# A change to a kernel

A Trainium2 kernel in raw Bass. Each change is traced through the code before it is run; then its result is given, and at the end why.

## The inputs

The reference program's inputs, by name, type and shape:

~~~text
L0_attn_x: float32 [2, 2048, 256]
L0_attn_Wq: float32 [256, 256]
L0_attn_Wk: float32 [256, 256]
L0_attn_Wv: float32 [256, 256]
L0_attn_Wg: float32 [256, 256]
L0_attn_Wo: float32 [256, 256]
L0_attn_Wb: float32 [256, 16]
L0_attn_Wa: float32 [256, 16]
L0_attn_dt_bias: float32 [16]
L0_attn_A_log: float32 [16]
L0_attn_norm_w: float32 [16]
L0_ffn_w_gate: int32 [768, 256]
L0_ffn_w_up: int32 [768, 256]
L0_ffn_w_down: int32 [256, 768]
L1_attn_Lambda_real: float32 [128]
L1_attn_Lambda_imag: float32 [128]
L1_attn_C_real: float32 [256, 128]
L1_attn_C_imag: float32 [256, 128]
L1_attn_param_D: float32 [256]
L1_attn_gamma: float32 [256]
L1_attn_beta: float32 [256]
L1_ffn_weights: float32 [256, 256]
L1_ffn_scale: float32 [256]
L1_ffn_bias: float32 [256]
~~~

## The kernel

This version passes the check below. Parts that the changes do not touch are left out, as marked.

~~~python
from contextlib import ExitStack
import concourse.bass as bass
from concourse import mybir
F32 = mybir.dt.float32
F32R = mybir.dt.float32r
I32 = mybir.dt.int32
ALU = mybir.AluOpType
ACT = mybir.ActivationFunctionType
AX_X = mybir.AxisListType.X
P = 128
DM = 256
KD = DM // P
HID = 768
MH = HID // P
NH, HD = 16, 16
G2 = NH * HD // P
BLK = 4
NT = 32
TB = 16
NBLK = NT // BLK
NG = NT * NH
CPG = 16
NLOAD = DM // CPG
TWO_PI_A = 6.28125
TWO_PI_B = 6.283185307179586 - 6.28125
N_CONST = 5 * P + 3 * 32 + 2 + 4 + 4
RSQRT_GUESS = 1597463007.0
ROUND = 12582912.0
# ... lines 29 to 32 left out
        self.eng, self.sem, self.n = eng, sem, 0
    def seq(self, ins):
        ins.then_inc(self.sem, 1)
        self.n += 1
        self.eng.wait_ge(self.sem, self.n)
# ... lines 38 to 43 left out
def rows_of(ap):
    return ap.rearrange("(k p) n -> p k n", p=P)
def all_rows(ap, n):
    return bass.AP(tensor=ap.tensor, offset=0, ap=[[0, P], [1, n]])
def rsqrt_start(v, own, val, y, t, src, times, eps):
    own.seq(v.tensor_scalar(val, src, times, eps, ALU.mult, ALU.add))
    own.seq(v.tensor_scalar(t.bitcast(I32), val.bitcast(I32), 1, None, ALU.logical_shift_right))
def rsqrt_dve(v, own, dst, val, y, t):
    for to in (y, y, dst):
        own.seq(v.tensor_tensor(t, y, y, ALU.mult))
        own.seq(v.scalar_tensor_tensor(out=t, in0=t, scalar=-0.5, in1=val, op0=ALU.mult, op1=ALU.mult))
        own.seq(v.scalar_tensor_tensor(out=to, in0=t, scalar=1.5, in1=y, op0=ALU.add, op1=ALU.mult))
def rsqrt_pool(g, own, dst, val, y, t):
    for to in (y, y, dst):
        own.seq(g.tensor_tensor(t, y, y, ALU.mult))
        own.seq(g.tensor_tensor(t, t, val, ALU.mult))
        own.seq(g.tensor_scalar(t, t, -0.5, 1.5, ALU.mult, ALU.add))
# ... lines 61 to 64 left out
def build(nc, io):
    ctx = ExitStack()
    with ctx:
        def sem(name):
            return ctx.enter_context(nc.semaphore(name))
        def sb(name, cols, dt=F32):
            return ctx.enter_context(nc.sbuf_tensor(name, [P, cols], dt))
        B = Box()
        B.io = io
        B.nc = nc
        B.psum = ctx.enter_context(nc.psum_tensor("psum", [P, 4096], F32))[:]
        B.bank = [B.psum[:, 512 * i:512 * i + 512] for i in range(8)]
        B.X_sb = sb("X", NT * DM)
        B.X = B.X_sb[:].rearrange("p (t d) -> p t d", t=NT)
        B.stats = sb("ln_stats", 6 * BLK)
        B.mean_var = sb("ln_mean_var", 2 * NT)
        B.MV = B.mean_var[:].rearrange("p (t two) -> p t two", two=2)
        B.rstd = sb("ln_rstd", NT)
        B.newton = sb("newton", 3 * NT)
        B.consts = sb("consts", N_CONST)
        c = B.consts
        B.ident, B.upto, B.after, B.head_diag, B.flip = (c[:, i * P:(i + 1) * P] for i in range(5))
        B.seen, B.unseen = c[:, 5 * P:5 * P + 32], c[:, 5 * P + 32:5 * P + 64]
        B.parity, B.block_rows = c[:, 5 * P + 64:5 * P + 66], c[:, 5 * P + 66:5 * P + 70]
        B.pair_diag, B.minus_rows = c[:, 5 * P + 70:5 * P + 102], c[:, 5 * P + 102:5 * P + 106]
        B.ident_sb, B.unseen_sb = sb("ident_r", P), sb("unseen_r", 32)
        B.ident_r, B.unseen_r = B.ident_sb[:].bitcast(F32R), B.unseen_sb[:].bitcast(F32R)
        B.w_gate = sb("w_gate", KD * HID)
        B.w_up = sb("w_up", KD * HID)
        B.w_down = sb("w_down", MH * DM)
        B.w_bin = sb("w_bin", KD * DM)
        B.pow_re = sb("pow_re", P + 1)
        B.pow_im = sb("pow_im", P + 1)
        B.neg_pow_im = sb("neg_pow_im", P + 1)
        B.into_re = sb("into_re", P)
        B.into_im = sb("into_im", P)
        B.C_re = sb("C_re", DM)
        B.C_im = sb("C_im", DM)
        B.step_im_neg = sb("step_im_neg", 1)
        B.taps_dram = nc.dram_tensor("taps_scratch", (DM, 2 * P), F32, kind="Internal")
        B.P_dram = nc.dram_tensor("within_scratch", (NT, 65536), F32, kind="Internal")
        B.T_dram = nc.dram_tensor("inverse_scratch", (NT, 65536), F32, kind="Internal")
        S = Box()
        S.phase = sem("phase_end")
        S.dve, S.pool, S.act = sem("dve_own"), sem("pool_own"), sem("act_own")
# ... lines 110 to 115 stand in the diff
        block = ctx.enter_context(nc.Block())
        plan = (("start", 0), ("ffn", 0), ("gates", 0), ("delta", 0), ("ffn", 1), ("binary", 0), ("space", 0), ("binary", 1))
        made = {}
        def phase_memory(kind, shape, within=None):
            mem = ExitStack()
            def take(name, cols):
                return mem.enter_context(nc.sbuf_tensor(f"{kind}_{name}", [P, cols], F32))[:]
# ... lines 123 to 130 left out
        both = phase_memory("both", shared_memory)
# ... lines 132 to 138 left out
        B.X2, B.MV2, B.rows = made["late"].X2, made["late"].MV2, made["late"].rows
        B.bias_parts, B.thirty_second = made["late"].bias_parts, made["late"].thirty_second
# ... lines 141 to 146 left out
        def tensor(eng):
            steps = {"start": start_tensor, "ffn": ffn_tensor, "gates": gates_tensor, "delta": delta_tensor, "binary": binary_tensor,
                     "space": space_tensor}
            for n, (kind, run) in enumerate(plan):
                steps[kind](eng, B, made[kind], S, run)
                phase_end(eng, n)
        def scalar(eng):
# ... lines 154 to 156 left out
            for n, (kind, run) in enumerate(plan):
                steps[kind](eng, own, B, made[kind], S, run)
                phase_end(eng, n)
        def vector(eng):
# ... lines 161 to 163 left out
            for n, (kind, run) in enumerate(plan):
                steps[kind](eng, own, B, made[kind], S, run)
                phase_end(eng, n)
        def gpsimd(eng):
# ... lines 168 to 170 left out
            for n, (kind, run) in enumerate(plan):
                steps[kind](eng, own, B, made[kind], S, run)
                phase_end(eng, n)
        def sync(eng):
            steps = {"start": start_sync, "gates": gates_sync, "delta": delta_sync, "binary": binary_sync, "space": space_sync}
            for n, (kind, run) in enumerate(plan):
# ... lines 177 to 183 left out
        block.gpsimd(gpsimd)
        block.sync(sync)
def start_sems(S, sem):
# ... lines 187 to 202 stand in the diff
    for b in range(NBLK):
# ... lines 204 to 310 stand in the diff
    own.seq(v.bn_aggr(MV[:, t, :], s))
def norm_factors(v, own, B, MV):
    val, y, t = (B.newton[:, k * NT:(k + 1) * NT] for k in range(3))
    rsqrt_start(v, own, val, y, t, MV[:, :, 1], 1.0, 1e-5)
    own.seq(v.tensor_scalar(y.bitcast(I32), t.bitcast(I32), -1.0, RSQRT_GUESS, ALU.mult, ALU.add))
    rsqrt_dve(v, own, B.rstd[:], val, y, t)
def normalize(v, B, dst, X, MV, t):
    return v.tensor_scalar(dst, X[:, t, :], MV[:, t, 0:1], B.rstd[:, t:t + 1], ALU.subtract, ALU.mult)
def ffn_sems(S, sem):
    S.xn, S.xt_ps, S.xt_hi, S.xt_lo = sem("f_xn"), sem("f_xt_ps"), sem("f_xt_hi"), sem("f_xt_lo")
    S.gate_mm, S.up_mm, S.silu = sem("f_gate_mm"), sem("f_up_mm"), sem("f_silu")
    S.hid, S.hid_hi, S.hid_lo = sem("f_hid"), sem("f_hid_hi"), sem("f_hid_lo")
    S.out_mm, S.x_new = sem("f_out_mm"), sem("f_x_new")
def ffn_memory(M, take):
    M.xn = take("xn", BLK * DM)
    M.XT = [[[take(f"XT{s}{hl}{k}", 512) for k in range(KD)] for hl in range(2)] for s in range(2)]
    M.H = [[take(f"H{s}{hl}", MH * 512) for hl in range(2)] for s in range(2)]
    M.silu = [take(f"silu{i}", 512) for i in range(3)]
    M.hid = [take(f"hid{i}", 512) for i in range(3)]
def turn_block(pe, B, S, xn, b, count):
    n = count + b
    pe.wait_ge(S.xn, n + 1)
    for k in range(KD):
        if n > 0:
            pe.wait_ge(S.xt_lo, 2 * (n - 1) + k + 1)
        for j in range(BLK):
            i = pe.transpose(B.bank[4 + k][:, j * P:(j + 1) * P], xn[:, j * DM + k * P:j * DM + (k + 1) * P], B.ident)
        i.then_inc(S.xt_ps, 1)
def ffn_order(gate_up, prep, down):
    prep(0)
    for b in range(NBLK):
        for m in range(MH):
# ... lines 343 to 348 left out
def ffn_tensor(pe, B, M, S, run):
    blocks = 0 if run == 0 else NBLK
    base, tiles = MH * blocks, BLK * blocks
    def prep(b):
        turn_block(pe, B, S, M.xn, b, blocks)
    def gate_up(b, m):
        n = MH * b + m
# ... lines 356 to 359 left out
        for w, bank, done in ((B.w_gate, B.bank[n % 2], S.gate_mm), (B.w_up, B.bank[2 + n % 2], S.up_mm)):
            if w is B.w_up and n >= 2:
                pe.wait_ge(S.hid, base + n - 1)
            for k in range(KD):
# ... lines 364 to 367 left out
    def down(b):
        pe.wait_ge(S.hid_lo, base + MH * b + MH)
        for j in range(BLK):
# ... lines 371 to 374 left out
            for m in range(MH):
                for hl in range(2):
                    i = pe.matmul(o, M.H[b % 2][hl][:, m * 512 + j * P:m * 512 + (j + 1) * P].bitcast(F32R),
                                  B.w_down[:, m * DM:(m + 1) * DM].bitcast(F32R), start=(m == 0 and hl == 0),
                                  stop=(m == MH - 1 and hl == 1))
            i.then_inc(S.out_mm, 1)
    ffn_order(gate_up, prep, down)
def ffn_scalar(a, own, B, M, S, run):
    blocks = 0 if run == 0 else NBLK
    base = MH * blocks
    def prep(b):
        for k in range(KD):
            a.wait_ge(S.xt_ps, 2 * (blocks + b) + k + 1)
            if b >= 2:
                a.wait_ge(S.up_mm, base + MH * (b - 1))
            a.activation(M.XT[b % 2][0][k].bitcast(F32R), B.bank[4 + k][:], ACT.Copy).then_inc(S.xt_hi, 1)
    def gate_up(b, m):
        n = MH * b + m
# ... lines 393 to 395 left out
        a.activation(M.silu[n % 3], B.bank[n % 2][:], ACT.Silu, scale=1.0 / 127.0).then_inc(S.silu, 1)
# ... lines 397 to 399 left out
def ffn_vector(v, own, B, M, S, run):
    blocks = 0 if run == 0 else NBLK
    base, tiles = MH * blocks, BLK * blocks
    norm_factors(v, own, B, B.MV)
    def prep(b):
# ... lines 405 to 410 left out
        for k in range(KD):
            v.wait_ge(S.xt_hi, 2 * n + k + 1)
            v.tensor_tensor(M.XT[b % 2][1][k].bitcast(F32R), B.bank[4 + k][:], M.XT[b % 2][0][k], ALU.subtract).then_inc(S.xt_lo, 1)
# ... lines 414 to 424 left out
    def down(b):
        for j in range(BLK):
            t = BLK * b + j
            v.wait_ge(S.out_mm, tiles + t + 1)
            v.scalar_tensor_tensor(out=B.X[:, t, :], in0=B.bank[6 + t % 2][:, 0:DM], scalar=0.5 / (127.0 * 127.0),
                                   in1=B.X[:, t, :], op0=ALU.mult, op1=ALU.add).then_inc(S.x_new, 1)
# ... lines 431 to 433 left out
def ffn_gpsimd(g, own, B, M, S, run):
# ... lines 435 to 438 left out
    def gate_up(b, m):
# ... lines 440 to 442 left out
        g.tensor_tensor(lo.bitcast(F32R), M.hid[n % 3], hi, ALU.subtract).then_inc(S.hid_lo, 1)
# ... lines 444 to 447 left out
    S.b_xn, S.b_xt_ps, S.b_xt, S.b_mm = sem("b_xn"), sem("b_xt_ps"), sem("b_xt"), sem("b_mm")
    S.b_clip, S.b_x, S.b_weights, S.rows_in = sem("b_clip"), sem("b_x"), sem("b_weights"), sem("rows_in")
    S.moved = [sem(f"moved{b}") for b in range(NBLK)]
def late_memory(M, take):
    M.X2 = take("X", NT * DM).rearrange("p (t d) -> p t d", t=NT)
    M.MV2 = take("mean_var", 2 * NT).rearrange("p (t two) -> p t two", two=2)
    M.rows = [take(f"{n}_row", DM) for n in ("scale", "bias", "gamma", "beta")]
    M.bias_parts, M.thirty_second = take("bias_parts", DM), take("thirty_second", P)
def binary_memory(M, take):
    M.xn = [take(f"xn{i}", BLK * DM) for i in range(2)]
    M.XT = [[take(f"XT{s}{k}", 512) for k in range(KD)] for s in range(3)]
    M.Y = [take(f"Y{i}", 2 * DM) for i in range(4)]
def binary_tensor(pe, B, M, S, run):
    blocks, pairs = run * NBLK, run * NT // 2
    def turn(b):
        pe.wait_ge(S.b_xn, blocks + b + 1)
        for k in range(KD):
            if blocks + b > 0:
                pe.wait_ge(S.b_xt, 2 * (blocks + b - 1) + k + 1)
            for j in range(BLK):
                i = pe.transpose(B.bank[4 + k][:, j * P:(j + 1) * P], M.xn[b % 2][:, j * DM + k * P:j * DM + (k + 1) * P], B.ident)
            i.then_inc(S.b_xt_ps, 1)
    def project(b):
        pe.wait_ge(S.b_xt, 2 * (blocks + b) + 2)
        pe.wait_ge(S.b_weights, 1)
        for h in range(2):
# ... lines 474 to 480 left out
            for j in range(2):
                for k in range(KD):
                    i = pe.matmul(o[:, j * DM:(j + 1) * DM], M.XT[b % 3][k][:, (2 * h + j) * P:(2 * h + j + 1) * P],
                                  B.w_bin[:, k * DM:(k + 1) * DM], start=False, stop=(k == KD - 1), skip_group_check=True)
# ... lines 485 to 491 left out
def binary_scalar(a, own, B, M, S, run):
    blocks, pairs = run * NBLK, run * NT // 2
    for b in range(NBLK):
        for k in range(KD):
# ... lines 496 to 498 left out
            a.activation(M.XT[b % 3][k], B.bank[4 + k][:], ACT.Copy).then_inc(S.b_xt, 1)
def binary_vector(v, own, B, M, S, run):
    blocks, pairs = run * NBLK, run * NT // 2
# ... lines 502 to 508 left out
    def weights():
        scale_row, bias_row = B.rows[0], B.rows[1]
        parts = B.bias_parts.bitcast(F32R)
        v.tensor_scalar(B.thirty_second[0:64, :].bitcast(F32R), B.ident[0:64, :], 0.0, 1.0 / 32, ALU.mult, ALU.add)
        v.wait_ge(S.rows_in, 64)
        for k in range(KD):
            w = B.w_bin[:, k * DM:(k + 1) * DM]
# ... lines 516 to 518 left out
        v.tensor_tensor(parts[32:64, :], bias_row[32:64, :], B.bias_parts[32:64, :], ALU.subtract).then_inc(S.b_weights, 1)
# ... lines 520 to 543 left out
def binary_gpsimd(g, own, B, M, S, run):
    pairs = run * NT // 2
    X = B.X if run == 0 else B.X2
    for p in range(NT // 2):
        g.wait_ge(S.b_clip, pairs + p + 1)
        x = X[:, 2 * p:2 * p + 2, :]
        g.tensor_tensor(x, M.Y[p % 4].rearrange("p (j n) -> p j n", j=2), x, ALU.add).then_inc(S.b_x, 1)
def binary_sync(e, B, M, S, run):
    pairs = run * NT // 2
    if run == 0:
        for r, name in zip(B.rows, ("scale", "bias", "gamma", "beta")):
            e.dma_start(r, all_rows(B.io[name], DM)).then_inc(S.rows_in, 16)
# ... lines 556 to 561 left out
                    e.dma_start(B.X2[to:to + 32, t:t + 2, :], src).then_inc(S.moved[b], 16)
        return
    out = B.io["out"].rearrange("(t p) d -> p t d", p=P)
# ... lines 565 to 570 stand in the diff
    S.w_in, S.wo_in, S.vec_in = sem("d_w_in"), sem("d_wo_in"), sem("d_vec_in")
    S.a_xn, S.a_xt_ps, S.a_xt, S.a_logit = sem("a_xn"), sem("a_xt_ps"), sem("a_xt"), sem("a_logit")
    S.a_expb, S.a_neg, S.a_exp1, S.a_plus = sem("a_expb"), sem("a_neg"), sem("a_exp1"), sem("a_plus")
    S.a_ln, S.a_decay, S.a_cum, S.a_sum = sem("a_ln"), sem("a_decay"), sem("a_cum"), sem("a_sum")
    S.a_sums, S.a_last = sem("a_sums"), sem("a_last")
def shared_memory(M, take):
    M.w_in = take("w_in", KD * (QKVG + 2 * NH)).rearrange("p (k n) -> p k n", k=KD)
    M.w_out = take("w_out", KD * DM)
    M.beta, M.adec, M.eg, M.ekd = (take(n, NG) for n in ("beta", "adec", "eg", "ekd"))
    M.egl = take("egl", NT * 8)
def gates_memory(M, take):
    M.vec = take("vec", 2 * NH + 1)
    M.dt_row, M.A_row, M.nw_col = M.vec[:, 0:NH], M.vec[:, NH:2 * NH], M.vec[:, 2 * NH:]
    M.hexp = take("hexp", G2 * P)
# ... lines 585 to 590 stand in the diff
        e.dma_start(M.w_in[:, :, o:o + c], rows_of(io[name])).then_inc(S.w_in, 16)
    e.dma_start(M.dt_row, all_rows(io["dt_bias"], NH)).then_inc(S.vec_in, 16)
# ... lines 593 to 599 stand in the diff
    for b in range(NBLK):
        pe.wait_ge(S.a_xn, b + 1)
        for k in range(KD):
            if b > 0:
                pe.wait_ge(S.a_xt, 2 * (b - 1) + k + 1)
            for j in range(BLK):
                i = pe.transpose(bank[k][:, j * P:(j + 1) * P], M.xn[:, j * DM + k * P:j * DM + (k + 1) * P], B.ident)
            i.then_inc(S.a_xt_ps, 1)
        pe.wait_ge(S.a_xt, 2 * b + 2)
        for j in range(BLK):
            t = BLK * b + j
            o = bank[4 + t // 16][:, (t % 16) * 32:(t % 16) * 32 + 32]
# ... lines 612 to 617 stand in the diff
    for t in range(NT):
        i = pe.matmul(bank[2][0:NH, 4 * t:4 * t + 4], M.adec[:, t * NH:(t + 1) * NH], B.block_rows, start=True, stop=True)
    i.then_inc(S.a_sum, 1)
# ... lines 621 to 625 left out
def gates_scalar(a, own, B, M, S, run):
    bank = B.bank
    for b in range(NBLK):
        if b > 0:
            a.wait_ge(S.a_logit, b)
# ... lines 631 to 636 stand in the diff
        src = bank[4 + hf][:].rearrange("p (t n) -> p t n", n=32)
        a.activation(dst, src[:, :, 0:NH], ACT.Exp, scale=-1.0).then_inc(S.a_expb, 1)
    a.wait_ge(S.vec_in, 64)
    a.activation(M.A_row, M.A_row, ACT.Exp)
    a.wait_ge(S.a_neg, 1)
    a.activation(M.wk[2], M.wk[2], ACT.Exp, scale=-1.0).then_inc(S.a_exp1, 1)
# ... lines 643 to 645 left out
    a.activation(M.eg, bank[0][:], ACT.Exp)
    a.wait_ge(S.a_cum, 2)
    a.activation(M.ekd, bank[1][:], ACT.Exp)
    a.wait_ge(S.a_sum, 1)
    a.activation(M.sums[0:NH, :], bank[2][0:NH, 0:P], ACT.Copy).then_inc(S.a_sums, 1)
    a.wait_ge(S.a_last, 1)
    a.activation(M.egl.rearrange("p (n g) -> p g n", g=G2), bank[3][:, 0:2 * P].rearrange("p (g n) -> p g n", g=G2), ACT.Exp)
def gates_vector(v, own, B, M, S, run):
    bank, seq = B.bank, own.seq
    norm_factors(v, own, B, B.MV)
    for b in range(NBLK):
        if b > 0:
            v.wait_ge(S.a_xt_ps, 2 * b)
# ... lines 659 to 664 stand in the diff
        dst = w1[:, hf * 256:hf * 256 + 256].rearrange("p (t n) -> p t n", n=NH)
        src = bank[4 + hf][:].rearrange("p (t n) -> p t n", n=32)
        v.wait_ge(S.a_expb, hf + 1)
        seq(v.tensor_tensor(dst, src[:, :, NH:], bcast_mid(M.dt_row, 16), ALU.add))
    seq(v.tensor_scalar(w2, w1, -1.0, None, ALU.mult))
    v.tensor_tensor(w2, w1, w2, ALU.max).then_inc(S.a_neg, 1)
    seq(v.tensor_scalar(w0, w0, 1.0, None, ALU.add))
    v.reciprocal(M.beta, w0)
# ... lines 673 to 675 left out
    v.tensor_scalar(w2, w2, 1.0, None, ALU.add).then_inc(S.a_plus, 1)
    v.wait_ge(S.a_ln, 1)
    seq(v.scalar_tensor_tensor(out=w2, in0=w1, scalar=0.0, in1=w2, op0=ALU.max, op1=ALU.add))
# ... lines 679 to 684 stand in the diff
SLOTS = NT + LAG_OUT + 1
HALF_SOLVE = 30
def delta_sems(S, sem):
    S.p_xn, S.p_xt_ps, S.p_xt, S.p_qk, S.p_vg = sem("p_xn"), sem("p_xt_ps"), sem("p_xt"), sem("p_qk"), sem("p_vg")
    S.p_sq, S.p_guess, S.p_rs, S.p_qn, S.p_kn = sem("p_sq"), sem("p_guess"), sem("p_rs"), sem("p_qn"), sem("p_kn")
    S.p_v, S.p_tanh, S.p_gate = sem("p_v"), sem("p_tanh"), sem("p_gate")
    S.p_kb, S.p_kg, S.p_kd, S.p_qg = sem("p_kb"), sem("p_kg"), sem("p_kd"), sem("p_qg")
    S.f_du, S.f_d, S.f_e, S.f_kq_ps, S.f_kb_ps = sem("f_du"), sem("f_d"), sem("f_e"), sem("f_kq_ps"), sem("f_kb_ps")
    S.f_mv, S.f_kbt, S.f_qgt, S.f_kk, S.f_pt, S.f_at = (sem(n) for n in "f_mv f_kbt f_qgt f_kk f_pt f_at".split())
    S.i_out, S.i_in = [sem("i_out0"), sem("i_out1")], [sem("i_in0"), sem("i_in1")]
    S.i_step, S.i_back = sem("i_step"), [sem("i_back0"), sem("i_back1")]
    S.i_diag = [sem("i_diag0"), sem("i_diag1")]
    S.u_pad, S.u_mm, S.u_ut, S.u_wt = sem("u_pad"), sem("u_mm"), sem("u_ut"), sem("u_wt")
    S.s_ws, S.s_y, S.s_b, S.s_bm, S.s_x = sem("s_ws"), sem("s_y"), sem("s_b"), sem("s_bm"), sem("s_x")
    S.s_wide0, S.s_wide1 = sem("s_wide0"), sem("s_wide1")
    S.s_e0, S.s_1, S.s_e1, S.s_o, S.zero = sem("s_e0"), sem("s_1"), sem("s_e1"), sem("s_o"), sem("zero")
    S.o_sq, S.o_sb, S.o_guess, S.o_rs, S.o_mul, S.o_gate = (sem(n) for n in "o_sq o_sb o_guess o_rs o_mul o_gate".split())
    S.o_t_ps, S.o_t, S.o_w, S.o_x = sem("o_t_ps"), sem("o_t"), sem("o_w"), sem("o_x")
def delta_memory(M, take):
    def some(name, n, cols):
        return [take(f"{name}{i}", cols) for i in range(n)]
    M.xn_t, M.xT_t, M.sq = take("xn_t", DM), take("xT_t", DM), take("sq", 512)
    M.ssq, M.rs, M.rs_work = take("ssq", 32), take("rs", 32), take("rs_work", 96)
    M.Kn, M.Qn, M.Kb, M.Qg = (take(n, DM) for n in ("Kn", "Qn", "Kb", "Qg"))
    M.VK, M.Kd, M.gate = some("VK", 6, 512), some("Kd", 7, DM), some("gate", 8, DM)
    M.DU, M.E, M.KbT, M.MV = take("DU", 512), take("E", 512), take("KbT", DM), take("MV", 1024)
    M.QgT, M.AT, M.PT = some("QgT", 6, DM), some("AT", 6, 512), take("PT", 512)
    M.PR, M.tmp = some("PR", 2, 1024), take("tmp", 256)
    M.T = some("T", 2, NH * P)
    M.pad, M.UT, M.WT = take("pad", 4 * DM), take("UT", DM), some("WT", 4, DM)
    M.S0, M.X1, M.S1, M.E0, M.E1, M.Bm = some("S0", 2, P), take("X1", P), take("S1", P), take("E0", P), take("E1", P), take("Bm", P)
    M.wide = some("wide", 2, 512)
    M.yq = [[take(f"y{i}_block{q}", DM) for q in range(4)] for i in range(2)]
    M.o_sb, M.o_sq, M.oT = take("o_sb", DM), take("o_sq", DM), take("oT", DM)
    M.o_ss, M.o_rs, M.o_work = take("o_ss", NH), take("o_rs", NH), take("o_work", 3 * NH)
# ... lines 720 to 727 left out
def at(stage, t, *more):
    if 0 <= t < NT:
        stage(t, *more)
def delta_sync(e, B, M, S, run):
# ... lines 732 to 757 left out
    for n in range(SLOTS):
        at(within_out, n - LAG_FORM)
        if n % 2 == 0:
            if 0 <= (n - 2) // 2 < NT // 2:
                pair_in((n - 2) // 2)
            if 0 <= (n - 4) // 2 < NT // 2:
                pair_back((n - 4) // 2)
def delta_tensor(pe, B, M, S, run):
    bank = B.bank
    def turn_x(t):
# ... lines 768 to 772 left out
        for k in range(KD):
            i = pe.transpose(bank[7][:, DM + k * P:DM + (k + 1) * P], M.xn_t[:, k * P:(k + 1) * P], B.ident)
# ... lines 775 to 831 left out
    def apply(t):
# ... lines 833 to 838 left out
        else:
            pe.wait_ge(S.f_at, NT)
# ... lines 841 to 946 left out
def delta_scalar(a, own, B, M, S, run):
    bank = B.bank
    def keep_xt(t):
# ... lines 950 to 954 left out
        a.activation(M.xT_t, bank[7][:, DM:], ACT.Copy).then_inc(S.p_xt, 1)
# ... lines 956 to 960 left out
    def keep_v(t):
# ... lines 962 to 964 left out
        a.activation(of_heads(M.VK[t % 6], 0), heads(bank[5][:, 0:DM]), ACT.Copy).then_inc(S.p_v, 1)
    def tanh_g(t):
# ... lines 967 to 969 left out
        a.activation(M.gate[t % 8], bank[5][:, DM:], ACT.Tanh, scale=0.5).then_inc(S.p_tanh, 1)
    def exp_decays(t):
# ... lines 972 to 974 left out
        a.activation(M.E, bank[0][:], ACT.Exp).then_inc(S.f_e, 1)
# ... lines 976 to 984 left out
    def keep_kb(t):
# ... lines 986 to 988 left out
        a.activation(M.KbT, bank[2][:, 0:DM], ACT.Copy).then_inc(S.f_kbt, 1)
    def keep_qg(t):
# ... lines 991 to 993 left out
        a.activation(M.QgT[t % 6], bank[2][:, DM:], ACT.Copy).then_inc(S.f_qgt, 1)
# ... lines 995 to 1007 left out
    def keep_ut(t):
# ... lines 1009 to 1011 left out
        a.activation(M.UT, bank[3][:, 0:DM], ACT.Copy).then_inc(S.u_ut, 1)
# ... lines 1013 to 1044 left out
    def keep_o(t):
# ... lines 1046 to 1051 left out
        a.activation(M.o_sb, bank[5][:, 0:DM], ACT.Copy).then_inc(S.o_sb, 1)
    def keep_ot(t):
# ... lines 1054 to 1056 left out
        a.activation(M.oT, bank[7][:, 0:DM], ACT.Copy).then_inc(S.o_t, 1)
# ... lines 1058 to 1076 left out
def delta_vector(v, own, B, M, S, run):
    bank, seq = B.bank, own.seq
# ... lines 1079 to 1087 left out
    def guess_qk(t):
        val, y, tmp = (M.rs_work[:, k * 32:(k + 1) * 32] for k in range(3))
        rsqrt_start(v, own, val, y, tmp, M.ssq, 1.0, 1e-6)
        v.tensor_scalar(y.bitcast(I32), tmp.bitcast(I32), -1.0, RSQRT_GUESS, ALU.mult, ALU.add).then_inc(S.p_guess, 1)
    def keep_gate(t):
# ... lines 1093 to 1095 left out
        v.scalar_tensor_tensor(out=gate, in0=gate, scalar=1.0, in1=bank[5][:, DM:], op0=ALU.add, op1=ALU.mult).then_inc(S.p_gate, 1)
# ... lines 1097 to 1127 left out
    def solve(n, first, end):
# ... lines 1129 to 1131 left out
        R = M.PR[m % 2]
        R3 = R.rearrange("p (c i) -> p c i", i=SUB)
        for k in range(first, end):
            k += 0 if n % 2 else HALF_SOLVE
            if k == 0:
                v.wait_ge(S.i_in[m % 2], 16 * (m // 2 + 1))
                v.memset(R[:, 0:1024:SUB + 1], 1.0).then_inc(S.i_step, 1)
# ... lines 1139 to 1153 left out
        both = B.psum[:, 3072:4096].rearrange("p (s n) -> p s n", s=2)[:, :, 0:2 * SUB].rearrange("p s (g c) -> p s g c", g=G2)
        v.tensor_tensor(M.Bm.rearrange("p (s g c) -> p s g c", s=2, g=G2), both,
                        B.pair_diag.unsqueeze(1).unsqueeze(1).to_broadcast([P, 2, G2, SUB]), ALU.mult).then_inc(S.s_bm, 1)
    def new_state(t, half):
        v.wait_ge(S.s_bm, 2 * t + half + 1)
        if half == 0:
            v.wait_ge(S.s_e0, t + 1)
            v.tensor_tensor(M.X1, M.E0, M.Bm, ALU.subtract).then_inc(S.s_x, 1)
        else:
# ... lines 1163 to 1165 left out
            v.tensor_tensor(M.S0[(t + 1) % 2], M.E1, M.Bm, ALU.add).then_inc(S.s_x, 1)
# ... lines 1167 to 1169 left out
    def guess_o(t):
        val, y, tmp = (M.o_work[:, k * NH:(k + 1) * NH] for k in range(3))
        rsqrt_start(v, own, val, y, tmp, M.o_ss, 1.0 / HD, 1e-5)
        v.tensor_scalar(y.bitcast(I32), tmp.bitcast(I32), -1.0, RSQRT_GUESS, ALU.mult, ALU.add).then_inc(S.o_guess, 1)
# ... lines 1174 to 1177 left out
    def add_o(t):
        v.wait_ge(S.o_w, t + 1)
        v.tensor_tensor(B.X[:, t, :], bank[7][:, DM:], B.X[:, t, :], ALU.add).then_inc(S.o_x, 1)
# ... lines 1181 to 1217 left out
def delta_gpsimd(g, own, B, M, S, run):
    seq = own.seq
# ... lines 1220 to 1235 left out
    def root_qk(t):
        val, y, tmp = (M.rs_work[:, k * 32:(k + 1) * 32] for k in range(3))
# ... lines 1238 to 1264 left out
    def fade_first(t):
        end = M.egl[:, 8 * t:8 * t + 8]
        if t > 0:
            g.wait_ge(S.s_x, 2 * t)
        g.tensor_tensor(states(M.E0), states(M.S0[t % 2]), bcast_last(end[:, 0:4], SUB), ALU.mult).then_inc(S.s_e0, 1)
    def middle_state(t):
# ... lines 1271 to 1274 left out
        g.tensor_tensor(M.S1, M.E0, M.Bm, ALU.add).then_inc(S.s_1, 1)
    def fade_second(t):
        end = M.egl[:, 8 * t:8 * t + 8]
        g.wait_ge(S.s_1, t + 1)
        g.tensor_tensor(states(M.E1), states(M.S1), bcast_last(end[:, 4:8], SUB), ALU.mult).then_inc(S.s_e1, 1)
    def root_o(t):
        val, y, tmp = (M.o_work[:, k * NH:(k + 1) * NH] for k in range(3))
        g.wait_ge(S.o_guess, t + 1)
        rsqrt_pool(g, own, M.o_rs, val, y, tmp).then_inc(S.o_rs, 1)
# ... lines 1284 to 1301 left out
    S.toep_in = [sem(f"toeplitz_in{i}") for i in range(4)]
    S.n_rstd, S.n_xn, S.n_flip, S.n_gamma, S.n_u = sem("n_rstd"), sem("n_xn"), sem("n_flip"), sem("n_gamma"), sem("n_u")
# ... lines 1304 to 1326 left out
def space_tensor(pe, B, M, S, run):
# ... lines 1328 to 1333 left out
    def into(k):
# ... lines 1335 to 1339 left out
        pe.matmul(bank[2 * (k % 2) + 1][:], B.into_im[:], u, start=True, stop=True).then_inc(S.st_mm, 1)
    def out(k):
# ... lines 1342 to 1347 left out
        pe.matmul(y, B.neg_pow_im[:, 1:P + 1], M.Z[k % 2][1], start=False, stop=True).then_inc(S.st_y, 1)
# ... lines 1349 to 1378 left out
def space_vector(v, own, B, M, S, run):
# ... lines 1380 to 1382 left out
    lam_re, lam_im = B.pow_re[:, P:P + 1], B.pow_im[:, P:P + 1]
    C_re, C_im = bcast_mid(B.C_re[:], 2), bcast_mid(B.C_im[:], 2)
# ... lines 1385 to 1388 left out
    def new_states(k):
# ... lines 1390 to 1401 left out
        v.scalar_tensor_tensor(out=cur[1], in0=prev[0], scalar=lam_im, in1=cur[1], op0=ALU.mult, op1=ALU.add).then_inc(S.st_new, 1)
    def products(k):
# ... lines 1404 to 1408 left out
        v.tensor_tensor(two(M.W[0]), C_im, two(im), ALU.mult).then_inc(S.z_w, 1)
        v.tensor_tensor(two(z[1]), C_re, two(im), ALU.mult)
        v.wait_ge(S.z_w, 2 * k - 1)
        v.tensor_tensor(z[0], z[0], M.W[0], ALU.subtract).then_inc(S.z_re, 1)
        v.tensor_tensor(two(M.W[1]), C_im, two(re), ALU.mult).then_inc(S.z_w, 1)
        v.wait_ge(S.z_w, 2 * k)
        v.tensor_tensor(z[1], z[1], M.W[1], ALU.add).then_inc(S.z_im, 1)
    def add_within(i):
# ... lines 1417 to 1419 left out
        v.tensor_tensor(xv, bank[6 + i % 2][:].rearrange("p (c t) -> p t c", t=NT), xv, ALU.add).then_inc(S.h_x, 1)
        v.wait_ge(S.h_x, i + 1)
    def add_between(k):
        x = both_of(B.X2, k)
        v.wait_ge(S.st_y, k)
        v.tensor_tensor(x, two(bank[4 + k % 2][:]), x, ALU.add).then_inc(S.st_x, 1)
# ... lines 1426 to 1444 left out
def space_gpsimd(g, own, B, M, S, run):
    beta_row = B.rows[3]
    for k in range(TB):
        u = both_of(M.U, k)
        g.wait_ge(S.n_gamma, k + 1)
        g.tensor_tensor(u, u, bcast_mid(beta_row, 2), ALU.add).then_inc(S.n_u, 1)
# ... lines 1451 to 1470 left out
def kernel(_launch=None, **inputs):
# ... lines 1472 to 1476 left out
    B, L, D = x.shape
# ... lines 1478 to 1485 left out
    io = {n: nc.dram_tensor(f"in_{n}", a.shape, mybir.dt.from_np(a.dtype), kind="ExternalInput").ap()
          for n, a in arrays.items()}
    io["out"] = nc.dram_tensor("out", (B * L, D), F32, kind="ExternalOutput").ap()
# ... lines 1489 to 1494 left out
~~~

## The check

Each version is built for the chip and then run in the instruction-level simulator with its race detector on. The run must end, and the outputs must be finite and agree with the reference within bounds. A version can fail by a data race, a semaphore race, a deadlock, NaN or inf, wrong values, a read of memory that it has not written, or a refusal by the build. The simulator fills memory that was never written with NaN and refuses most reads of bytes that still belong to an earlier tile. The race detector takes semaphore waits and drains, with what follows from them, as order. Queue order serves between TensorE's matmuls and transposes, except in the row-tile case below; on another engine it does not order a compute instruction's write after an earlier compute instruction's read, whatever the distance. It also counts as data races, when nothing orders them, two engines on one PSUM bank and 32-partition quadrant, reads included; two matmuls from different row tiles of one tiling mode into one bank and quadrant; and two Pool instructions in which different Q7 cores both read or both write the same 16 partitions, the cores being counted from each operand's start partition. A wait on an engine's compute instruction covers its earlier compute instructions. Most reads of SBUF or PSUM bytes last written under another tensor's name are refused, padding included.

## Change 1, to the kernel above

~~~diff
--- before.py
+++ after.py
@@ -110,6 +110,7 @@
         start_sems(S, sem)
         ffn_sems(S, sem)
         binary_sems(S, sem)
+        taps_sems(S, sem)
         gates_sems(S, sem)
         delta_sems(S, sem)
         space_sems(S, sem)
@@ -187,16 +188,9 @@
     S.consts_in = sem("consts_in")
     S.x_in = [sem(f"x_in{b}") for b in range(NBLK)]
     S.raw_in = [sem(f"raw_in{i}") for i in range(4)]
-    S.lam_in, S.skip_in = sem("lam_in"), sem("skip_in")
-    S.exp_lam, S.angle, S.sines = sem("exp_lam"), sem("angle"), sem("sines")
-    S.pow_ready, S.pow_turn, S.c_ready, S.tap_mm = sem("pow_ready"), sem("pow_turn"), sem("c_ready"), sem("tap_mm")
-    S.taps_ready, S.taps_out = sem("taps_ready"), sem("taps_out")
     S.out = sem("out_done")
 def start_memory(M, take):
     M.raw = [take("raw_gate", KD * HID), take("raw_up", KD * HID), take("raw_down", MH * DM), take("raw_bin", KD * DM)]
-    M.lam, M.Craw, M.work = take("lam", 2), take("Craw", 2 * DM), take("work", 24)
-    M.tmp, M.ctmp = take("tmp", 2 * P), take("ctmp", 2 * DM)
-    M.taps = take("taps", KD * 2 * P).rearrange("p (k n) -> p k n", k=KD)
 def start_sync(e, B, M, S, run):
     io = B.io
     e.dma_start(B.consts[:], io["consts"]).then_inc(S.consts_in, 16)
@@ -204,107 +198,30 @@
         for q in range(4):
             rows = bass.AP(tensor=io["x"].tensor, offset=((q % 2) * 2048 + (q // 2) * 32 + BLK * b * 64) * DM, ap=[[DM, 32], [64 * DM, BLK], [1, DM]])
             e.dma_start(B.X[32 * q:32 * q + 32, BLK * b:BLK * b + BLK, :], rows).then_inc(S.x_in[b], 16)
-    for i, (name, k) in enumerate((("w_gate", KD), ("w_up", KD), ("w_down", MH))):
-        raw = M.raw[i].bitcast(I32).rearrange("p (k n) -> p k n", k=k)
-        e.dma_start(raw, rows_of(io[name])).then_inc(S.raw_in[i], 16)
-    e.dma_start(M.raw[3].rearrange("p (k n) -> p k n", k=KD), rows_of(io["w_bin"])).then_inc(S.raw_in[3], 16)
-    e.dma_start(M.lam[:, 0:1], io["lam_re"].rearrange("(n a) -> n a", a=1)).then_inc(S.lam_in, 16)
-    e.dma_start(M.lam[:, 1:2], io["lam_im"].rearrange("(n a) -> n a", a=1)).then_inc(S.lam_in, 16)
-    e.dma_start(M.Craw[:, 0:DM], io["C_re"]).then_inc(S.lam_in, 16)
-    e.dma_start(M.Craw[:, DM:], io["C_im"]).then_inc(S.lam_in, 16)
-    e.dma_start(M.work[:, 16:18], io["param_D"]).then_inc(S.skip_in, 16)
-    e.wait_ge(S.taps_ready, KD)
-    e.dma_start(B.taps_dram.ap().rearrange("(k p) n -> p k n", p=P), M.taps).then_inc(S.taps_out, 16)
-    e.wait_ge(S.taps_out, 16)
 def start_gpsimd(g, own, B, M, S, run):
     for i, w in enumerate((B.w_gate, B.w_up, B.w_down)):
         g.wait_ge(S.raw_in[i], 16)
         own.seq(g.tensor_copy(w[:].bitcast(F32R), M.raw[i].bitcast(I32)))
 def start_scalar(a, own, B, M, S, run):
-    def col(k):
-        return M.work[:, k:k + 1]
-    a.wait_ge(S.lam_in, 64)
-    own.seq(a.activation(M.work[:, 0:2], M.lam, ACT.Exp))
-    a.activation(col(2), col(0), ACT.Exp, scale=-1.0).then_inc(S.exp_lam, 1)
-    a.wait_ge(S.angle, 1)
-    a.activation(col(5), col(4), ACT.Sin)
-    a.activation(col(6), col(4), ACT.Sin, scale=0.5).then_inc(S.sines, 1)
-    a.wait_ge(S.pow_turn, 1)
-    a.activation(B.into_re[:], B.bank[0][:, 0:P], ACT.Copy)
-    a.activation(B.into_im[:], B.bank[0][:, P:2 * P], ACT.Copy)
+    io = B.io
+    for i, (name, k) in enumerate((("w_gate", KD), ("w_up", KD), ("w_down", MH))):
+        raw = M.raw[i].bitcast(I32).rearrange("p (k n) -> p k n", k=k)
+        a.dma_start(raw, rows_of(io[name])).then_inc(S.raw_in[i], 16)
+    a.dma_start(M.raw[3].rearrange("p (k n) -> p k n", k=KD), rows_of(io["w_bin"])).then_inc(S.raw_in[3], 16)
 def start_tensor(pe, B, M, S, run):
     pe.wait_ge(S.consts_in, 16)
-    pe.wait_ge(S.pow_ready, 1)
-    pe.transpose(B.bank[0][:, 0:P], B.pow_re[:, 0:P], B.ident)
-    pe.transpose(B.bank[0][:, P:2 * P], B.pow_im[:, 0:P], B.ident).then_inc(S.pow_turn, 1)
-    pe.wait_ge(S.c_ready, 1)
-    for k in range(KD):
-        o = B.bank[1 + k][:, 0:P]
-        pe.matmul(o, B.C_re[:, k * P:(k + 1) * P], B.pow_re[:, 0:P], start=True, stop=False)
-        pe.matmul(o, B.C_im[:, k * P:(k + 1) * P], B.neg_pow_im[:, 0:P], start=False, stop=True).then_inc(S.tap_mm, 1)
 def start_vector(v, own, B, M, S, run):
-    seq = own.seq
-    def col(k):
-        return M.work[:, k:k + 1]
     v.wait_ge(S.consts_in, 16)
     v.tensor_copy(B.ident_r, B.ident)
     v.tensor_copy(B.unseen_r, B.unseen)
-    v.wait_ge(S.raw_in[3], 16)
-    seq(v.tensor_scalar(M.raw[3], M.raw[3], 0.0, 2.0, ALU.is_ge, ALU.mult))
-    v.tensor_scalar(B.w_bin[:], M.raw[3], -1.0, None, ALU.add)
-    v.wait_ge(S.exp_lam, 1)
-    seq(v.tensor_scalar(col(3), col(1), 1.0 / (TWO_PI_A + TWO_PI_B), ROUND, ALU.mult, ALU.add))
-    seq(v.tensor_scalar(col(3), col(3), -ROUND, None, ALU.add))
-    seq(v.scalar_tensor_tensor(out=col(4), in0=col(3), scalar=-TWO_PI_A, in1=col(1), op0=ALU.mult, op1=ALU.add))
-    seq(v.scalar_tensor_tensor(out=col(4), in0=col(3), scalar=-TWO_PI_B, in1=col(4), op0=ALU.mult, op1=ALU.add))
-    v.tensor_scalar(col(4), col(4), 3.1415925, -3.1415925, ALU.min, ALU.max).then_inc(S.angle, 1)
-    v.memset(B.pow_re[:, 0:1], 1.0)
-    v.memset(B.pow_im[:, 0:1], 0.0)
-    v.memset(M.taps, 0.0)
-    v.wait_ge(S.sines, 1)
-    seq(v.tensor_tensor(col(7), col(6), col(6), ALU.mult))
-    seq(v.tensor_scalar(col(7), col(7), -2.0, 1.0, ALU.mult, ALU.add))
-    v.tensor_tensor(B.pow_re[:, 1:2], col(7), col(2), ALU.mult)
-    seq(v.tensor_tensor(B.pow_im[:, 1:2], col(5), col(2), ALU.mult))
-    w = 1
-    while w < P:
-        R, I = B.pow_re[:, 1:1 + w], B.pow_im[:, 1:1 + w]
-        br, bi = B.pow_re[:, w:w + 1], B.pow_im[:, w:w + 1]
-        v.tensor_scalar(M.tmp[:, 0:w], I, bi, None, ALU.mult)
-        seq(v.tensor_scalar(M.tmp[:, P:P + w], I, br, None, ALU.mult))
-        v.scalar_tensor_tensor(out=B.pow_re[:, 1 + w:1 + 2 * w], in0=R, scalar=br, in1=M.tmp[:, 0:w], op0=ALU.mult, op1=ALU.subtract)
-        seq(v.scalar_tensor_tensor(out=B.pow_im[:, 1 + w:1 + 2 * w], in0=R, scalar=bi, in1=M.tmp[:, P:P + w], op0=ALU.mult, op1=ALU.add))
-        w *= 2
-    seq(v.tensor_scalar(B.step_im_neg[:], B.pow_im[:, P:P + 1], -1.0, None, ALU.mult))
-    v.tensor_scalar(B.neg_pow_im[:], B.pow_im[:], -1.0, None, ALU.mult).then_inc(S.pow_ready, 1)
-    seq(v.tensor_scalar(col(8), B.pow_re[:, 1:2], -1.0, None, ALU.add))
-    v.tensor_tensor(col(9), col(0), col(0), ALU.mult)
-    seq(v.tensor_tensor(col(10), col(1), col(1), ALU.mult))
-    seq(v.tensor_tensor(col(9), col(9), col(10), ALU.add))
-    seq(v.reciprocal(col(9), col(9)))
-    v.tensor_tensor(col(11), B.pow_im[:, 1:2], col(1), ALU.mult)
-    seq(v.tensor_tensor(col(12), col(8), col(0), ALU.mult))
-    seq(v.tensor_tensor(col(13), col(11), col(12), ALU.subtract))
-    seq(v.tensor_tensor(col(13), col(13), col(9), ALU.mult))
-    v.tensor_tensor(col(11), B.pow_im[:, 1:2], col(0), ALU.mult)
-    seq(v.tensor_tensor(col(12), col(8), col(1), ALU.mult))
-    seq(v.tensor_tensor(col(14), col(11), col(12), ALU.add))
-    seq(v.tensor_tensor(col(14), col(14), col(9), ALU.mult))
-    seq(v.tensor_scalar(col(14), col(14), -1.0, None, ALU.mult))
-    v.tensor_scalar(M.ctmp[:, 0:DM], M.Craw[:, DM:], col(14), None, ALU.mult)
-    seq(v.tensor_scalar(M.ctmp[:, DM:], M.Craw[:, DM:], col(13), None, ALU.mult))
-    seq(v.scalar_tensor_tensor(out=B.C_re[:], in0=M.Craw[:, 0:DM], scalar=col(13), in1=M.ctmp[:, 0:DM], op0=ALU.mult, op1=ALU.subtract))
-    v.scalar_tensor_tensor(out=B.C_im[:], in0=M.Craw[:, 0:DM], scalar=col(14), in1=M.ctmp[:, DM:], op0=ALU.mult, op1=ALU.add).then_inc(S.c_ready, 1)
-    v.wait_ge(S.skip_in, 16)
-    for k in range(KD):
-        v.wait_ge(S.tap_mm, k + 1)
-        seq(v.tensor_copy(M.taps[:, k, P:2 * P], B.bank[1 + k][:, 0:P]))
-        v.tensor_tensor(M.taps[:, k, P:P + 1], M.taps[:, k, P:P + 1], M.work[:, 16 + k:17 + k], ALU.add).then_inc(S.taps_ready, 1)
     for t in range(NT):
         if t % BLK == 0:
             v.wait_ge(S.x_in[t // BLK], 64)
+        if t == NT // 2:
+            v.wait_ge(S.raw_in[3], 16)
+            own.seq(v.tensor_scalar(M.raw[3], M.raw[3], 0.0, 2.0, ALU.is_ge, ALU.mult))
+            v.tensor_scalar(B.w_bin[:], M.raw[3], -1.0, None, ALU.add)
         tile_stats(v, own, B, B.X, B.MV, t)
-    v.wait_ge(S.taps_out, 16)
 def tile_stats(v, own, B, X, MV, t):
     s = B.stats[:, 6 * (t % BLK):6 * (t % BLK) + 6]
     own.seq(v.bn_stats(s, X[:, t, :]))
@@ -565,6 +482,113 @@
     for b in range(NBLK):
         e.wait_ge(S.b_x, pairs + 2 * (b + 1))
         e.dma_start(out[:, BLK * b:BLK * b + BLK, :], B.X2[:, BLK * b:BLK * b + BLK, :]).then_inc(S.out, 16)
+def taps_sems(S, sem):
+    S.lam_in, S.skip_in = sem("lam_in"), sem("skip_in")
+    S.exp_lam, S.angle, S.sines = sem("exp_lam"), sem("angle"), sem("sines")
+    S.pow_ready, S.pow_turn, S.c_ready, S.tap_mm = sem("pow_ready"), sem("pow_turn"), sem("c_ready"), sem("tap_mm")
+    S.taps_ready, S.taps_out = sem("taps_ready"), sem("taps_out")
+def taps_memory(M, take):
+    M.lam, M.Craw, M.work = take("lam", 2), take("Craw", 2 * DM), take("work", 24)
+    M.tmp, M.ctmp = take("tmp", 2 * P), take("ctmp", 2 * DM)
+    M.taps = take("taps", KD * 2 * P).rearrange("p (k n) -> p k n", k=KD)
+def taps_load(e, B, M, S):
+    io = B.io
+    e.dma_start(M.lam[:, 0:1], io["lam_re"].rearrange("(n a) -> n a", a=1)).then_inc(S.lam_in, 16)
+    e.dma_start(M.lam[:, 1:2], io["lam_im"].rearrange("(n a) -> n a", a=1)).then_inc(S.lam_in, 16)
+    e.dma_start(M.Craw[:, 0:DM], io["C_re"]).then_inc(S.lam_in, 16)
+    e.dma_start(M.Craw[:, DM:], io["C_im"]).then_inc(S.lam_in, 16)
+    e.dma_start(M.work[:, 16:18], io["param_D"]).then_inc(S.skip_in, 16)
+def taps_store(e, B, M, S):
+    e.wait_ge(S.taps_ready, KD)
+    e.dma_start(B.taps_dram.ap().rearrange("(k p) n -> p k n", p=P), M.taps).then_inc(S.taps_out, 16)
+    e.wait_ge(S.taps_out, 16)
+def taps_exponents(a, own, M, S):
+    a.wait_ge(S.lam_in, 64)
+    own.seq(a.activation(M.work[:, 0:2], M.lam, ACT.Exp))
+    a.activation(M.work[:, 2:3], M.work[:, 0:1], ACT.Exp, scale=-1.0).then_inc(S.exp_lam, 1)
+def taps_sines(a, M, S):
+    a.wait_ge(S.angle, 1)
+    a.activation(M.work[:, 5:6], M.work[:, 4:5], ACT.Sin)
+    a.activation(M.work[:, 6:7], M.work[:, 4:5], ACT.Sin, scale=0.5).then_inc(S.sines, 1)
+def taps_keep_powers(a, B, S):
+    a.wait_ge(S.pow_turn, 1)
+    a.activation(B.into_re[:], B.bank[6][:, 0:P], ACT.Copy)
+    a.activation(B.into_im[:], B.bank[6][:, P:2 * P], ACT.Copy)
+def taps_turn_powers(pe, B, S):
+    pe.wait_ge(S.pow_ready, 1)
+    pe.transpose(B.bank[6][:, 0:P], B.pow_re[:, 0:P], B.ident)
+    pe.transpose(B.bank[6][:, P:2 * P], B.pow_im[:, 0:P], B.ident).then_inc(S.pow_turn, 1)
+def taps_products(pe, B, S):
+    pe.wait_ge(S.c_ready, 1)
+    for k in range(KD):
+        o = B.bank[(3, 7)[k]][:, 0:P]
+        pe.matmul(o, B.C_re[:, k * P:(k + 1) * P], B.pow_re[:, 0:P], start=True, stop=False)
+        pe.matmul(o, B.C_im[:, k * P:(k + 1) * P], B.neg_pow_im[:, 0:P], start=False, stop=True).then_inc(S.tap_mm, 1)
+def taps_angle(v, own, B, M, S):
+    seq = own.seq
+    def col(k):
+        return M.work[:, k:k + 1]
+    v.wait_ge(S.exp_lam, 1)
+    seq(v.tensor_scalar(col(3), col(1), 1.0 / (TWO_PI_A + TWO_PI_B), ROUND, ALU.mult, ALU.add))
+    seq(v.tensor_scalar(col(3), col(3), -ROUND, None, ALU.add))
+    seq(v.scalar_tensor_tensor(out=col(4), in0=col(3), scalar=-TWO_PI_A, in1=col(1), op0=ALU.mult, op1=ALU.add))
+    seq(v.scalar_tensor_tensor(out=col(4), in0=col(3), scalar=-TWO_PI_B, in1=col(4), op0=ALU.mult, op1=ALU.add))
+    v.tensor_scalar(col(4), col(4), 3.1415925, -3.1415925, ALU.min, ALU.max).then_inc(S.angle, 1)
+    v.memset(B.pow_re[:, 0:1], 1.0)
+    v.memset(B.pow_im[:, 0:1], 0.0)
+    v.memset(M.taps, 0.0)
+def taps_double(v, own, B, M, first, end):
+    seq, w = own.seq, first
+    while w < end:
+        R, I = B.pow_re[:, 1:1 + w], B.pow_im[:, 1:1 + w]
+        br, bi = B.pow_re[:, w:w + 1], B.pow_im[:, w:w + 1]
+        v.tensor_scalar(M.tmp[:, 0:w], I, bi, None, ALU.mult)
+        seq(v.tensor_scalar(M.tmp[:, P:P + w], I, br, None, ALU.mult))
+        v.scalar_tensor_tensor(out=B.pow_re[:, 1 + w:1 + 2 * w], in0=R, scalar=br, in1=M.tmp[:, 0:w], op0=ALU.mult, op1=ALU.subtract)
+        seq(v.scalar_tensor_tensor(out=B.pow_im[:, 1 + w:1 + 2 * w], in0=R, scalar=bi, in1=M.tmp[:, P:P + w], op0=ALU.mult, op1=ALU.add))
+        w *= 2
+def taps_first_powers(v, own, B, M, S):
+    seq = own.seq
+    def col(k):
+        return M.work[:, k:k + 1]
+    v.wait_ge(S.sines, 1)
+    seq(v.tensor_tensor(col(7), col(6), col(6), ALU.mult))
+    seq(v.tensor_scalar(col(7), col(7), -2.0, 1.0, ALU.mult, ALU.add))
+    v.tensor_tensor(B.pow_re[:, 1:2], col(7), col(2), ALU.mult)
+    seq(v.tensor_tensor(B.pow_im[:, 1:2], col(5), col(2), ALU.mult))
+    taps_double(v, own, B, M, 1, 16)
+def taps_last_powers(v, own, B, M, S):
+    taps_double(v, own, B, M, 16, P)
+    own.seq(v.tensor_scalar(B.step_im_neg[:], B.pow_im[:, P:P + 1], -1.0, None, ALU.mult))
+    v.tensor_scalar(B.neg_pow_im[:], B.pow_im[:], -1.0, None, ALU.mult).then_inc(S.pow_ready, 1)
+def taps_weights(v, own, B, M, S):
+    seq = own.seq
+    def col(k):
+        return M.work[:, k:k + 1]
+    seq(v.tensor_scalar(col(8), B.pow_re[:, 1:2], -1.0, None, ALU.add))
+    v.tensor_tensor(col(9), col(0), col(0), ALU.mult)
+    seq(v.tensor_tensor(col(10), col(1), col(1), ALU.mult))
+    seq(v.tensor_tensor(col(9), col(9), col(10), ALU.add))
+    seq(v.reciprocal(col(9), col(9)))
+    v.tensor_tensor(col(11), B.pow_im[:, 1:2], col(1), ALU.mult)
+    seq(v.tensor_tensor(col(12), col(8), col(0), ALU.mult))
+    seq(v.tensor_tensor(col(13), col(11), col(12), ALU.subtract))
+    seq(v.tensor_tensor(col(13), col(13), col(9), ALU.mult))
+    v.tensor_tensor(col(11), B.pow_im[:, 1:2], col(0), ALU.mult)
+    seq(v.tensor_tensor(col(12), col(8), col(1), ALU.mult))
+    seq(v.tensor_tensor(col(14), col(11), col(12), ALU.add))
+    seq(v.tensor_tensor(col(14), col(14), col(9), ALU.mult))
+    seq(v.tensor_scalar(col(14), col(14), -1.0, None, ALU.mult))
+    v.tensor_scalar(M.ctmp[:, 0:DM], M.Craw[:, DM:], col(14), None, ALU.mult)
+    seq(v.tensor_scalar(M.ctmp[:, DM:], M.Craw[:, DM:], col(13), None, ALU.mult))
+    seq(v.scalar_tensor_tensor(out=B.C_re[:], in0=M.Craw[:, 0:DM], scalar=col(13), in1=M.ctmp[:, 0:DM], op0=ALU.mult, op1=ALU.subtract))
+    v.scalar_tensor_tensor(out=B.C_im[:], in0=M.Craw[:, 0:DM], scalar=col(14), in1=M.ctmp[:, DM:], op0=ALU.mult, op1=ALU.add).then_inc(S.c_ready, 1)
+def taps_keep(v, own, B, M, S):
+    v.wait_ge(S.skip_in, 16)
+    for k in range(KD):
+        v.wait_ge(S.tap_mm, k + 1)
+        own.seq(v.tensor_copy(M.taps[:, k, P:2 * P], B.bank[(3, 7)[k]][:, 0:P]))
+        v.tensor_tensor(M.taps[:, k, P:P + 1], M.taps[:, k, P:P + 1], M.work[:, 16 + k:17 + k], ALU.add).then_inc(S.taps_ready, 1)
 QKVG = 4 * DM
 SUB = 32
 def gates_sems(S, sem):
@@ -585,6 +609,7 @@
     M.sums = take("sums", P)
     M.xn, M.XT = take("xn", BLK * DM), [take("XT0", 512), take("XT1", 512)]
     M.wk = [take(f"wk{i}", NG) for i in range(3)]
+    taps_memory(M, take)
 def gates_sync(e, B, M, S, run):
     io = B.io
     for name, o, c in (("Wb", QKVG, NH), ("Wa", QKVG + NH, NH), ("Wq", 0, DM), ("Wk", DM, DM), ("Wv", 2 * DM, DM), ("Wg", 3 * DM, DM)):
@@ -593,7 +618,9 @@
     e.dma_start(M.A_row, all_rows(io["A_log"], NH)).then_inc(S.vec_in, 16)
     e.dma_start(M.nw_col, io["norm_w"]).then_inc(S.vec_in, 16)
     e.dma_start(M.hexp, io["hexp"]).then_inc(S.vec_in, 16)
+    taps_load(e, B, M, S)
     e.dma_start(M.w_out.rearrange("p (k n) -> p k n", k=KD), rows_of(io["Wo"])).then_inc(S.wo_in, 16)
+    taps_store(e, B, M, S)
 def gates_tensor(pe, B, M, S, run):
     bank = B.bank
     pe.wait_ge(S.w_in, 96)
@@ -612,6 +639,10 @@
             for k in range(KD):
                 i = pe.matmul(o, M.XT[k][:, j * P:(j + 1) * P], M.w_in[:, k, QKVG:], start=(k == 0), stop=(k == KD - 1))
         i.then_inc(S.a_logit, 1)
+        if b == 5:
+            taps_turn_powers(pe, B, S)
+        if b == 6:
+            taps_products(pe, B, S)
     pe.wait_ge(S.a_decay, 1)
     pe.matmul(bank[0][:], B.upto, M.adec, start=True, stop=True).then_inc(S.a_cum, 1)
     pe.matmul(bank[1][:], B.after, M.adec, start=True, stop=True).then_inc(S.a_cum, 1)
@@ -631,6 +662,12 @@
         for k in range(KD):
             a.wait_ge(S.a_xt_ps, 2 * b + k + 1)
             a.activation(M.XT[k], bank[k][:], ACT.Copy).then_inc(S.a_xt, 1)
+        if b == 0:
+            taps_exponents(a, own, M, S)
+        if b == 1:
+            taps_sines(a, M, S)
+        if b == 6:
+            taps_keep_powers(a, B, S)
     a.wait_ge(S.a_logit, NBLK)
     for hf in range(2):
         dst = M.wk[0][:, hf * 256:hf * 256 + 256].rearrange("p (t n) -> p t n", n=NH)
@@ -659,6 +696,15 @@
         for j in range(BLK):
             i = normalize(v, B, M.xn[:, j * DM:(j + 1) * DM], B.X, B.MV, BLK * b + j)
         i.then_inc(S.a_xn, 1)
+        if b == 1:
+            taps_angle(v, own, B, M, S)
+        if b == 2:
+            taps_first_powers(v, own, B, M, S)
+        if b == 3:
+            taps_last_powers(v, own, B, M, S)
+        if b == 4:
+            taps_weights(v, own, B, M, S)
+    taps_keep(v, own, B, M, S)
     w0, w1, w2 = M.wk
     v.wait_ge(S.vec_in, 64)
     for hf in range(2):
@@ -679,6 +725,7 @@
     seq(v.tensor_scalar(w2, w2, -1.0, None, ALU.mult))
     v.tensor_tensor(M.adec.rearrange("p (t n) -> p t n", n=NH), w2.rearrange("p (t n) -> p t n", n=NH),
                     bcast_mid(M.A_row, NT), ALU.mult).then_inc(S.a_decay, 1)
+    v.wait_ge(S.taps_out, 16)
 def gates_gpsimd(g, own, B, M, S, run):
     pass
 LAG_FORM, LAG_PAD, LAG_APPLY, LAG_SCAN, LAG_OUT = 1, 4, 5, 6, 7
~~~

### Trace

1. Hunks in order.
   - `build` gains `taps_sems(S, sem)`.
   - `start_sems` and `start_memory` lose the tap semaphores and the tensors `lam, Craw, work, tmp, ctmp, taps`.
   - `start_sync` keeps consts and X. The four raw loads move to the scalar queue.
   - `start_scalar` and `start_tensor` lose their tap arithmetic. `start_vector` converts `w_bin` at t = 16.
   - New `taps_*` functions use bank 6 for the turned powers and banks 3 and 7 for the products.
   - `gates_memory` gains the tap tensors. `gates_sync` gains loads and a store.
   - The gates loops gain calls: tensor at b = 5 and 6, scalar at 0, 1 and 6, vector at 1, 2, 3 and 4. `taps_keep` follows the vector loop, and `v.wait_ge(S.taps_out, 16)` comes at the end.

2. Semaphores. The removed names are exp_lam, angle, sines, pow_ready, pow_turn, c_ready, tap_mm, taps_ready, taps_out, lam_in and skip_in. The same eleven are created in `taps_sems`, so the total is unchanged. Each is used in one phase with run 0 only, so no count needs a base.

3. Start phase, raw loads. `a.dma_start(raw, ...)` is issued from ACT, a plain copy, and both sides are I32 or both F32, so no cast is asked of HWDGE. Pool waits `raw_in[i] >= 16` for i = 0..2 and Vector waits `raw_in[3] >= 16`. Each semaphore carries one DMA. Could a raw load still be landing when ffn takes those bytes? All four are waited for by an engine that then ends its phase, so the phase order carries them. The body of `phase_end` is left out; the new code asks of it nothing beyond ordering one phase's accesses before the next.

4. Start phase, Vector. At t = 16, `x_in[4]` is waited for, then `raw_in[3]`. The in-place `is_ge, mult` runs under `own.seq`, then `w_bin` is written without a wait. Next comes `own.seq(v.bn_stats(...))`, whose wait covers the earlier write. `ident_r` and `unseen_r` are covered in the same way. The last instruction of the phase is the `bn_aggr` under seq. The DMA waits dropped with the removed blocks (`lam_in`, `skip_in`, `taps_out`) guard only the tap work that moved.

5. Does anything between start and gates read the moved results? `pow_re`, `pow_im`, `neg_pow_im`, `into_re/im`, `C_re/im` and `step_im_neg` have no reader in the printed ffn code. Their printed readers are in `space_tensor` and `space_vector`, at plan index 6, after gates at index 2. No reader of `taps_dram` is printed; its `toeplitz_in` semaphores are created beside the space ones.

6. Memory. The tap tensors take 2 + 512 + 24 + 256 + 512 + 512 = 1818 columns, 7272 bytes. Gates had 33 + 256 + 128 + 1024 + 1024 + 1536 = 4001 columns of its own. Delta alone takes T 4096, VK 3072, AT 3072, gate 2048 and PR 2048, already 14336. Gates is therefore not the peak. Names such as `gates_tmp` are new under the prefix, and no duplicate appears among the printed takes.

7. Are the gates tap bytes written under their own names before reads? `lam`, `Craw` and `work[16:18]` come from DMA. Four loads give lam_in 64, which `a.wait_ge(S.lam_in, 64)` takes in full, and skip_in is 16 from one load. `work` columns 0:3 are from scalar, 3:5 from Vector, 5:7 from scalar, 7:15 from Vector. `M.tmp[0:w]` and `[P:P+w]` are written before each use. `M.taps` is memset whole, so the store's left half is zero and not unwritten.

8. Could `taps_load` overwrite live ffn memory? It stands behind the `w_in` and `vec_in` loads in the same function. Those already write phase memory of gates, behind whatever wait the left-out lines of `sync` hold. The new loads need the same order and no stronger one.

9. Deadlock. NBLK = 8, so b = 5 and 6 exist.
   - b = 0: Vector raises a_xn to 1, PE turns (a_xt_ps 2), scalar raises a_xt to 2 and then does the exponents, which need only DMA.
   - b = 1: Vector waits a_xt_ps 2, normalizes, raises a_xn to 2, and only then waits exp_lam. Scalar waits a_logit 1, which PE gives after a_xt 2. It handles block 1 once PE has turned it, then waits for angle. Vector gives angle without needing scalar again.
   - b = 2: Vector needs a_xt_ps 4; PE's block 1 turns need a_xt 1 and 2, already met. Then sines is met.
   - b = 3 gives pow_ready and b = 4 gives c_ready, with only Vector's own waits inside.

10. Later trips. PE at b = 5 waits pow_ready after a_logit 6; Vector passed b = 3 earlier because a_xn 6 was needed. PE at b = 6 waits c_ready, given at Vector's b = 4. Scalar at b = 6 waits pow_turn after its copies raise a_xt to 14; PE gave it at b = 5. Vector at b = 7 waits a_xt_ps 14, from PE's turns at b = 6, then `taps_keep` waits tap_mm 1 and 2, issued behind a_logit 7. No arrow points back. PE's a_decay wait needs Vector past `taps_keep`, which needs only skip_in, from a DMA load, and tap_mm. Vector's last wait needs the sync store, which needs taps_ready 2, raised in `taps_keep`. The store sits behind loads that wait on no compute. The graph is acyclic.

11. PSUM. The loop uses banks 0, 1 (turns) and 4, 5 (`bank[4 + t // 16]`). Bank 6 is written by PE, then read by scalar after pow_turn; PE has no later printed use of it in gates. Bank 3 is read by Vector after tap_mm 1 while PE may write bank 7, a different bank. Bank 7 is read after tap_mm 2. Is bank 3 reused? Scalar reads `bank[3][:, 0:2 * P]` after a_last, so PE writes it late. PE first waits `a_decay`, which Vector increments after its `own.seq(v.tensor_copy(...bank...))`. Ordered. Bank 2 and banks 0, 1 are untouched by the taps.

12. Accumulation. Products for k = 0 start True then False in bank 3, k = 1 likewise in bank 7; no other open group shares either bank. Transposes accumulate nothing and stay fp32.

13. Same-engine hazards on Vector. In `taps_double`, `pow_re` is written without seq, then `pow_im` under seq, and that wait covers both the write and the reads of `tmp` before w doubles. The split 1..8 and 16..64 gives the same seven trips. `taps_last_powers` reads `pow_im[P]`, written at w = 64. The memsets of column 0 are covered by seqs long before `neg_pow_im` reads them. `taps_weights` starts with col(8) from settled `pow_re`; col(9) is covered by the seq on col(10), and col(11) by the seq on col(12). `C_im` is raised with c_ready, which also covers `C_re`.

14. Cross-engine. PE reads `neg_pow_im` at b = 6, covered by its pow_ready wait at b = 5. Scalar writes col 5, 6 after angle, and Vector reads them after sines. The DMA into columns 16:18 touches other bytes than col 0:15. The add in `taps_keep` follows the seq'd copy, and its increment covers both for the store. `M.taps` is not reused until Vector has passed taps_out 16.

15. Values. The operations, constants and scales are copied unchanged; `M.work[:, 2:3]` is col(2), and `(3, 7)[k]` matches in writer and reader. Sin and Exp lie in different tables, and the Trainium skill's page on activation LUTs says the compiler places a load before each activation that needs one, so only time is at stake.

16. Weighing. No fault was found. The riskiest new access is the pair of products into bank 3 beside the later a_last use of that bank, closed by PE's `pe.wait_ge(S.a_decay, 1)`. The riskiest wait is scalar's angle at b = 1, closed by Vector giving angle after exp_lam, which scalar raises at b = 0, without needing scalar again. What remains is the unseen phase code. The forecast is that the version passes.

Verdict before the run: it passes the check (chance of passing: 90 in 100).

### Result

The version passed the check. It also gave the right result on a Trainium2 chip.

## Why change 1 passed

A near version failed with a data race:

~~~text
PsumBankConflict: PSUM bank conflict (core 0): DVE READ(psum) and the earlier PE WRITE(psum) both use PSUM bank 7, partitions 0-31, and nothing orders them: the earlier instruction is PE instruction #950 and engine DVE is only synchronized with PE instructions through #948.
Prior Instruction I-1195 :  PE Matmult out=[dt.float32@psum_set+3712:[[4096, 128], [1, 128]]] in=[dt.float32@neg_pow_im_set:[[129, 128], [1, 128]], dt.float32@C_im_set+128:[[256, 128], [1, 128]]] start_tensor_calc=False stop_tensor_calc=True tile_size=(128, 128) tile_position=(0, 0)  update:S[tap_mm]++1
[cut]
~~~

From that version to this one:

~~~diff
--- before.py
+++ after.py
@@ -522,5 +522,5 @@
     pe.wait_ge(S.c_ready, 1)
     for k in range(KD):
-        o = B.bank[7][:, k * P:(k + 1) * P]
+        o = B.bank[(3, 7)[k]][:, 0:P]
         pe.matmul(o, B.C_re[:, k * P:(k + 1) * P], B.pow_re[:, 0:P], start=True, stop=False)
         pe.matmul(o, B.C_im[:, k * P:(k + 1) * P], B.neg_pow_im[:, 0:P], start=False, stop=True).then_inc(S.tap_mm, 1)
@@ -588,5 +588,5 @@
     for k in range(KD):
         v.wait_ge(S.tap_mm, k + 1)
-        own.seq(v.tensor_copy(M.taps[:, k, P:2 * P], B.bank[7][:, k * P:(k + 1) * P]))
+        own.seq(v.tensor_copy(M.taps[:, k, P:2 * P], B.bank[(3, 7)[k]][:, 0:P]))
         v.tensor_tensor(M.taps[:, k, P:P + 1], M.taps[:, k, P:P + 1], M.work[:, 16 + k:17 + k], ALU.add).then_inc(S.taps_ready, 1)
 QKVG = 4 * DM
~~~

The easiest place to break was the overlap of the two tap products with Vector's copy of the first. `taps_products` raises `tap_mm` once per k, while `taps_keep` waits only for `v.wait_ge(S.tap_mm, k + 1)`. At k = 0 Vector may read while TensorE runs the k = 1 matmuls. The line that keeps this right is `o = B.bank[(3, 7)[k]][:, 0:P]`, matched by `B.bank[(3, 7)[k]][:, 0:P]` in the copy: the read uses bank 3 and the open writes use bank 7.

The near version put both products in bank 7, at `k * P:(k + 1) * P`. Its message names a PE write at offset 3712 = 7 × 512 + 128, the k = 1 half, by instruction #950. DVE was synchronized only through #948, which fits the last k = 0 matmul. The columns are disjoint, yet the conflict stands. The rule comes from the message and from the skill page on PSUM: two engines may not use one bank and quadrant at once, whatever the columns, and the guard must go by bank.

The later use of bank 3 in gates comes behind `pe.wait_ge(S.a_decay, 1)`, after Vector's copy. The version also gave the right result on the chip; the near version on a chip is not run.

The trace in hindsight. Step 11 decided it: "Bank 3 is read by Vector after tap_mm 1 while PE may write bank 7, a different bank". That is exactly where the near version broke. Step 16 ranked the later use of bank 3 as the riskiest access, but the near version failed between Vector's copy of the first product and TensorE's write of the second.

Steps 3 and 8 rested on the left-out `phase_end` and `sync` lines, step 5 on unprinted readers, and step 11 on the unprinted writer behind `a_last`. Step 15's "Sin and Exp lie in different tables" was a guess, harmless to values. The pass settles these doubts for the check, and the right chip result agrees.

To carry over. When one engine drains matmul results one by one while TensorE writes the next, check that results signalled by separate increments lie in different PSUM banks (or quadrants), since disjoint columns of one bank do not separate the engines.
